# A change to a kernel

A Trainium2 kernel in raw Bass. Each change is traced through the code before it is run; then its result is given, and at the end why.

## The inputs

From the reference program:

~~~python
kernel_name = 'mk_adaln_d2_jaxref_r8_e86b7f'
~~~

The reference program's inputs, by name, type and shape:

~~~text
L0_attn_x: float32 [8, 1024, 128]
L0_attn_Wq: float32 [512, 128]
L0_attn_Wk: float32 [512, 128]
L0_attn_Wv: float32 [1024, 128]
L0_ffn_w_q: float32 [128, 2048]
L0_ffn_bn_gamma: float32 [2048]
L0_ffn_bn_beta: float32 [2048]
L0_ffn_keys: float32 [8, 32, 2, 128]
L0_ffn_down_embed: float32 [1024, 128]
L0_ffn_up_embed: float32 [1024, 128]
L0_c: float32 [8, 128]
L0_wmod: float32 [128, 768]
L1_attn_W_qkva: float32 [384, 128]
L1_attn_gamma: float32 [128]
L1_ffn_W_r: float32 [128, 128]
L1_ffn_W_k: float32 [128, 128]
L1_ffn_W_v: float32 [128, 128]
L1_ffn_mu_r: float32 [128]
L1_ffn_mu_k: float32 [128]
L1_c: float32 [8, 128]
L1_wmod: float32 [128, 768]
~~~

## The kernel

This version passes the check below. Parts that the changes do not touch are left out, as marked.

~~~python
from contextlib import ExitStack
import concourse.bass as bass
from concourse import mybir
P = 128
B, N, D = 8, 1024, 128
TB = N // P
TT = B * TB
H, R = 8, 64
G = 16
NK, TOPK = 32, 8
LAG, DEEP = 5, 8
ROW_STEPS = (3, 4, 5, 6, 7, 8, 11, 12)
OUT_0, OUT_1, WEIGHTS, MAXIMA = 2, 9, 13, 14
LOW_LAG = 2
LN_EPS, BN_EPS, NORM_EPS = 1e-5, 1e-5, 1e-12
HALF = N // 2
ALU = mybir.AluOpType
ACT = mybir.ActivationFunctionType
AX = mybir.AxisListType
# ... lines 20 to 25 stand in the diff
    ap = ap.unsqueeze(axis)
    shape = list(ap.shape)
    shape[axis] = count
    return ap.broadcast_to(shape)
class Chain:
    def __init__(self, eng, sem, base):
        self.eng, self.sem, self.base, self.n = eng, sem, base, 0
# ... lines 33 to 36 left out
def build_modulation(nc, tag, cT, wmod, small_ident, mod, first_cols, last_gate, ones, banks):
    with ExitStack() as ctx:
        c_sb = ctx.enter_context(nc.sbuf_tensor(f"c_sb{tag}", [P, B], F32))
        w_sb = ctx.enter_context(nc.sbuf_tensor(f"wmod_sb{tag}", [P, 6 * D], F32))
        e_sb = ctx.enter_context(nc.sbuf_tensor(f"e_sb{tag}", [P, 3, B], F32))
        id_sb = ctx.enter_context(nc.sbuf_tensor(f"small_ident{tag}", [B, B], F32))
        pick = ctx.enter_context(nc.sbuf_tensor(f"pick{tag}", [B, B, P], F32))
        rows = ctx.enter_context(nc.sbuf_tensor(f"mod_rows{tag}", [B, 6 * D], F32))
# ... lines 45 to 57 left out
        def part(k):
            return slice(k * 384, (k + 1) * 384)
        @block.sync
        def _(sp):
            sp.dma_start(c_sb[:], cT).then_inc(loaded, 16)
            sp.dma_start(id_sb[:], small_ident).then_inc(loaded, 16)
            sp.dma_start(w_sb[:], wmod).then_inc(loaded, 16)
        @block.scalar
        def _(act):
            act.wait_ge(loaded, 48)
            nc.scalar.activation(e_sb[:, 0, :], c_sb[:], ACT.Exp, scale=-1.0).then_inc(exp_done, 1)
            for b in range(B):
                act.wait_ge(bank_full, 2 * b + 1)
                nc.scalar.activation(mod[:, 0:3, b, :], banks[b % 2][:, 0:384].rearrange("p (j d) -> p j d", j=3), ACT.Copy).then_inc(low_read, 1)
        @block.tensor
        def _(pe):
            pe.wait_ge(loaded, 48)
            pe.wait_ge(silu_ready, 1)
            for k in range(2):
                mm = nc.tensor.matmul(banks[0][0:B, k * 512:k * 512 + 384], e_sb[:, 1, :], w_sb[:, part(k)], start=True, stop=True)
            mm.then_inc(rows_full, 1)
            for j in range(2):
                mm = nc.tensor.matmul(banks[1][:, j * B:(j + 1) * B], w_sb[:, j * D:(j + 1) * D], e_sb[:, 1, :], start=True, stop=True)
            mm.then_inc(cols_full, 1)
            pe.wait_ge(rows_ready, 1)
            pe.wait_ge(cols_read, 2)
            for b in range(B):
# ... lines 85 to 87 left out
                for k in range(2):
                    nc.tensor.matmul(banks[b % 2][:, k * 512:k * 512 + 384], pick[:, b, :], rows[:, part(k)], start=True, stop=True).then_inc(bank_full, 1)
        @block.vector
        def _(dve):
# ... lines 92 to 97 left out
            nc.vector.tensor_tensor(e_sb[:, 1, :], e_sb[:, 2, :], c_sb[:], ALU.mult).then_inc(silu_ready, 1)
# ... lines 99 to 114 left out
            for j in range(2):
                nc.vector.tensor_scalar(first_cols[:, j], banks[1][:, j * B:(j + 1) * B], float(j), None, ALU.add).then_inc(cols_read, 1)
# ... lines 117 to 122 left out
def build_attention(nc, x_dram, w_qk, wv, xt, mod, first_cols, ident, ident_dram, half_neg, bank2, ring, obank, x_scratch):
    with ExitStack() as ctx:
        def sb(name, shape, dt=F32):
            return ctx.enter_context(nc.sbuf_tensor(name, shape, dt))
        def sem(name):
            return ctx.enter_context(nc.semaphore(name))
# ... lines 129 to 197 left out
        turns = sem("turns")
        primed = [hT_f_ready, lo_ready, w_ready, rows_maxed, neg_ready, *st_free, o_read, ring_o_read]
        def iteration_uses(b, h):
            g, last = b * H + h, b == B - 1
            more = not (last and h == H - 1)
# ... lines 203 to 327 left out
        def _(act):
            def wait_full(b, at):
                act.wait_ge(ring_full[bank_of(at)], filled(at))
            def turned_h(b, ahead):
                for k in range(2):
                    at = located(b, "t", ahead, k)
                    wait_full(b, at)
                    for dst, ready in ((hT_h, hT_h_ready), (hT_f, hT_f_ready)):
                        nc.scalar.activation(dst[:, k * HALF:(k + 1) * HALF], ring[bank_of(at)][:], ACT.Identity,
                                             bias=first_cols[:, 0, b + ahead:b + ahead + 1], scale=first_cols[:, 1, b + ahead:b + ahead + 1]).then_inc(ready, 1)
# ... lines 338 to 376 left out
            def body(b, first, last):
                for h in range(H):
                    more = not (last and h == H - 1)
# ... lines 380 to 403 left out
        def _(dve):
# ... lines 405 to 437 left out
            def second_norm(link, n, b):
# ... lines 439 to 455 left out
                else:
# ... lines 457 to 460 left out
                    nc.vector.tensor_tensor(xt[:, tiles], centred[:, four], spread(mod[:, 3, b], 1, 4), ALU.add).then_inc(h2_ready, 1)
            def gated_values(b, part):
# ... lines 463 to 465 left out
                nc.vector.tensor_tensor(wv_gated[:, two], wv_sb[:, two], spread(mod[:, 2, b], 1, 2), ALU.mult).then_inc(wv_ready, 1)
# ... lines 467 to 473 left out
            def q_and_k(b, h):
# ... lines 475 to 477 left out
                for k in range(2):
# ... lines 479 to 481 left out
                    nc.vector.tensor_tensor(q_lm[s][0:R, cols], bank[0:R, :], q_hh[s][0:R, cols].bitcast(F32), ALU.subtract).then_inc(lo_ready, 1)
                    nc.vector.tensor_tensor(k_hl[s][R:P, cols], bank[R:P, :], k_hl[s][0:R, cols].bitcast(F32), ALU.subtract).then_inc(lo_ready, 1)
            def fine_h(b):
                for k in range(2):
# ... lines 486 to 488 left out
                    nc.vector.tensor_tensor(hT_l[:, cols], hT_f[:, cols], hT_h[:, cols].bitcast(F32), ALU.subtract).then_inc(hT_l_ready, 1)
# ... lines 490 to 521 left out
            def body(b, first, last):
                for h in range(H):
                    g, more = b * H + h, not (last and h == H - 1)
# ... lines 525 to 555 left out
            nc.vector.tensor_tensor(w_qk_l[:], w_qk_sb[:], w_qk_h[:].bitcast(F32), ALU.subtract).then_inc(w_split, 1)
# ... lines 557 to 574 left out
        def _(pe):
# ... lines 576 to 578 left out
            def take(b, at):
                if at >= 2:
                    sem_, count = released(at - 2)
                    pe.wait_ge(sem_, count + 1)
# ... lines 583 to 585 left out
            def turn_h(b, ahead):
                for k in range(2):
# ... lines 588 to 590 left out
                    for i in range(4):
                        mm = nc.tensor.transpose(bank[:, i * P:(i + 1) * P], x1_next[:, 4 * k + i, :], ident[:])
# ... lines 593 to 616 left out
            def turn_max(b, h):
                pe.wait_ge(max_ready, b * H + h + 1)
                for k in range(2):
                    at = located(b, "r", h, k)
                    bank = take(b, at)
                    for i in range(4):
                        mm = nc.tensor.matmul(bank[0:1, i * P:(i + 1) * P], row_max[:, 4 * k + i:4 * k + i + 1], ident_r[:], start=True, stop=True)
# ... lines 624 to 645 left out
            def outputs(b, h, half):
# ... lines 647 to 651 left out
                for j in (3, 0, 1, 2):
                    out = bank[:, 0:D + 1] if j == 3 else obank[half][:, j * (D + 1):(j + 1) * (D + 1)]
                    mm = nc.tensor.matmul(out, sums[half][:, j * P:(j + 1) * P], w_out[h % 2][:], start=True, stop=True)
                    if j == 3:
                        give(at, mm)
                mm.then_inc(o_full, 1)
            def body(b, first, last):
                for h in range(H):
                    more = not (last and h == H - 1)
                    for s in range(2 * TB):
                        scores(b, h, s)
                        if s in ROW_STEPS and more:
# ... lines 664 to 669 left out
                        if s == WEIGHTS and more:
# ... lines 671 to 673 left out
                        if s == MAXIMA and more:
# ... lines 675 to 682 left out
            turn_max(0, 0)
            q_and_k(0, 1, 0)
            batches(body)
            for s in range(LAG):
                product(B - 1, H - 1, step_before(s, LAG)[1])
# ... lines 688 to 694 stand in the diff
        def sb(name, shape, dt=F32):
            return ctx.enter_context(nc.sbuf_tensor(name, shape, dt))
        def sem(name):
            return ctx.enter_context(nc.semaphore(name))
        wq_sb = sb("pk_wq", [P, G, P])
        wqT = sb("pk_wqT", [P, G, D])
        keysT = sb("keysT", [P, G, NK])
        keys_s = sb("keys_scaled", [P, G, NK])
        gamma = sb("pk_gamma", [P, G])
        beta = sb("pk_beta", [P, G])
        tile_sum = sb("tile_sum", [P, D])
# ... lines 706 to 715 stand in the diff
        sum_done = sem("pk_sum")
        mean_ready = sem("pk_mean")
        hc_ready = sem("pk_hc")
        gram_done = sem("pk_gram")
        cov_ready = sem("pk_cov")
# ... lines 721 to 726 left out
        steps = sem("pk_steps")
        block = ctx.enter_context(nc.Block())
        @block.sync
        def _(sp):
            for dst, src in ((wq_sb, "w_q"), (wqT, "w_qT"), (keysT, "keysT"), (gamma, "bn_gamma"), (beta, "bn_beta")):
# ... lines 732 to 742 stand in the diff
        @block.gpsimd
        def _(pool):
            pool.wait_ge(var_ready, 1)
            nc.gpsimd.tensor_tensor(var[:, 2, :], var[:, 1, :], half_neg[:, 0:G], ALU.pow).then_inc(rstd_ready, 1)
        @block.vector
        def _(dve):
            link = Chain(dve, steps, 0)
            nc.vector.tensor_reduce(tile_sum[:], hc[:].rearrange("p t d -> p d t"), AX.X, ALU.add).then_inc(tile_sum_ready, 1)
            dve.wait_ge(sum_done, 1)
            nc.vector.tensor_scalar(mean_b[:], banks[0][:, 0:D], 1.0 / ntok, None, ALU.mult).then_inc(mean_ready, 1)
            dve.wait_ge(mean_ready, 1)
            for b in range(B):
                tiles = slice(b * TB, (b + 1) * TB)
                nc.vector.tensor_tensor(hc[:, tiles, :], hc[:, tiles, :], spread(mean_b[:], 1, TB), ALU.subtract).then_inc(hc_ready, 1)
# ... lines 757 to 763 stand in the diff
                groups = slice(4 * k, 4 * k + 4)
                dve.wait_ge(wc_full, k + 1)
                nc.vector.tensor_tensor(prod[:], banks[2 + k % 2][:].rearrange("p (g d) -> p g d", g=4), wqT[:, groups, :], ALU.mult).then_inc(wc_read, 1)
                dve.wait_ge(wc_read, k + 1)
                link(nc.vector.tensor_reduce(var[:, 0, groups], prod[:], AX.X, ALU.add))
            nc.vector.tensor_scalar(var[:, 1, :], var[:, 0, :], BN_EPS, None, ALU.add).then_inc(var_ready, 1)
            dve.wait_ge(rstd_ready, 1)
            link(nc.vector.tensor_tensor(var[:, 3, :], var[:, 2, :], gamma[:], ALU.mult))
            nc.vector.tensor_tensor(keys_s[:], keysT[:], spread(var[:, 3, :], 2, NK), ALU.mult).then_inc(keys_ready, 1)
# ... lines 773 to 778 stand in the diff
            pe.wait_ge(tile_sum_ready, 1)
            nc.tensor.matmul(banks[0][:, 0:D], ones[:], tile_sum[:], start=True, stop=True).then_inc(sum_done, 1)
# ... lines 781 to 787 stand in the diff
                if t % TB == 0:
                    pe.wait_ge(hc_ready, t // TB + 1)
                mm = nc.tensor.matmul(banks[0][:, 0:D], hc[:, t, :], hc[:, t, :], start=(t == 0), stop=(t == TT - 1))
            mm.then_inc(gram_done, 1)
            pe.wait_ge(cov_ready, 1)
            for k in range(4):
                if k >= 2:
                    pe.wait_ge(wc_read, k - 1)
                for g in range(4):
                    mm = nc.tensor.matmul(banks[2 + k % 2][:, g * D:(g + 1) * D], wq_sb[:, 4 * k + g, :], cov[:], start=True, stop=True)
                mm.then_inc(wc_full, 1)
            pe.wait_ge(keys_ready, 1)
            for g in range(G):
                mm = nc.tensor.matmul(wide[:, g * NK:(g + 1) * NK], wqT[:, g, :], keys_s[:, g, :], start=True, stop=True)
# ... lines 802 to 810 stand in the diff
        def sem(name):
            return ctx.enter_context(nc.semaphore(name))
        low_hot = sb("low_hot", [P, P, P], F16)
        hcT = sb("hcT", [P, 2 * P])
        hT = sb("pk_hT", [P, 2 * P])
        act_g = sb("act_g", [P, 8, 2 * P])
        z = sb("z", [P, 8, 2, P])
        sims = sb("sims", [P, 2, 2, H, NK])
# ... lines 819 to 821 left out
        slot_ids = sb("slot_ids", [P, SLOTS, 2 * H], F16)
        best = sb("best", [P, 2 * H, TOPK])
        best_i = sb("best_i", [P, 2, TOPK, H], U16)
        hot = sb("hot", [P, SLOTS, P], F16)
        chosen_u = sb("chosen_u", [P, 3, P], U32)
        to_turn = sb("to_turn", [P, 3, P])
        expd = sb("expd", [P, 2 * H, TOPK])
        tot = sb("tot", [P, 2, 2 * H])
        ids = sb("ids", [P, 2, P, 2], F16)
# ... lines 831 to 836 stand in the diff
        stage_ready = sem("ex_stage")
        x_back = sem("ex_x_back")
        turns = sem("ex_turns")
        apart = sem("ex_apart")
        steps = sem("ex_steps")
# ... lines 842 to 844 left out
        sims_full = sem("ex_sims_full")
        sims_read = sem("ex_sims_read")
# ... lines 847 to 849 left out
        cast_done = sem("ex_cast")
        weights_ready = sem("ex_weights")
        turned = sem("ex_turned")
        ids_ready = sem("ex_ids")
        coarse_ready = sem("ex_coarse")
        fine_ready = sem("ex_fine")
        hots_ready = sem("ex_hots")
        g_full = sem("ex_g_full")
        g_ready = sem("ex_g_ready")
        w_full = sem("ex_w_full")
        z_ready = sem("ex_z")
        out_full = sem("ex_out_full")
        out_read = sem("ex_out_read")
        sim_bank = [banks[2], banks[3]]
        turn_bank, h_bank = banks[0], banks[1]
        block = ctx.enter_context(nc.Block())
        @block.sync
        def _(sp):
            sp.dma_start(x2[:], x_scratch).then_inc(x_back, 16)
            for dst, src in later_loads:
                sp.dma_start(dst[:], src).then_inc(x_back, 16)
            sp.wait_ge(x_back, 16 + 16 * len(later_loads))
        @block.scalar
        def _(act):
            def front(u):
                act.wait_ge(turned_h, u + 1)
                nc.scalar.activation(hcT[:], h_bank[:, 0:2 * P], ACT.Copy).then_inc(hcT_ready, 1)
                for q in range(2):
                    act.wait_ge(sims_full, 2 * u + q + 1)
                    nc.scalar.activation(sims[:, q].rearrange("p s h k -> p (s h k)"), sim_bank[q][:], ACT.Copy).then_inc(sims_read, 1)
            def uncentred(u):
                nc.scalar.activation(hT[:], h_bank[:, 0:2 * P], ACT.Identity, bias=mean_col[:]).then_inc(hT_ready, 1)
            def exponentials(u):
                act.wait_ge(less_max, u + 1)
# ... lines 884 to 899 stand in the diff
            nc.scalar.sem_inc(out_read, 1)
            front(0)
# ... lines 902 to 924 stand in the diff
            x_top, y_top = top[:, 0], top[:, 1]
            x_id, y_id = (top_i[:, s].rearrange("p g k -> p k g") for s in range(2))
            def front(u, base):
                link = Chain(dve, steps, base)
                dve.wait_ge(sims_read, 2 * u + 2)
                nc.vector.sem_inc(apart, 1)
# ... lines 931 to 935 left out
                nc.vector.sem_inc(apart, 1)
# ... lines 937 to 940 left out
                nc.vector.tensor_tensor(cand[:, :, 0:8], spread(x_top[:, :, 0], 2, 8), y_top, ALU.add)
                nc.vector.tensor_tensor(cand[:, :, 8:12], spread(x_top[:, :, 1], 2, 4), y_top[:, :, 0:4], ALU.add)
                nc.vector.tensor_tensor(cand[:, :, 12:16].rearrange("p g (a b) -> p g a b", a=2), spread(x_top[:, :, 2:4], 3, 2), spread(y_top[:, :, 0:2], 2, 2), ALU.add)
                link(nc.vector.tensor_tensor(cand[:, :, 16:20], x_top[:, :, 4:8], spread(y_top[:, :, 0], 2, 4), ALU.add))
                nc.vector.sem_inc(apart, 1)
                for g in range(2 * H):
                    nc.vector.max(best[:, g, :], cand[:, g, :])
                for at, a, n in ((0, 0, 8), (8, 1, 4), (12, 2, 2), (14, 3, 2)):
                    nc.vector.scalar_tensor_tensor(slot_ids[:, at:at + n, :], spread(x_id[:, a, :], 1, n), float(NK), y_id[:, 0:n, :], ALU.mult, ALU.add)
                link(nc.vector.scalar_tensor_tensor(slot_ids[:, 16:20, :], x_id[:, 4:8, :], float(NK), spread(y_id[:, 0, :], 1, 4), ALU.mult, ALU.add))
                nc.vector.tensor_tensor(expd[:], best[:], spread(best[:, :, 0], 2, TOPK), ALU.subtract).then_inc(less_max, 1)
                nc.vector.sem_inc(apart, 1)
# ... lines 953 to 955 left out
                link(nc.vector.tensor_tensor(hot[:], spread(best_i[:].rearrange("p q k h -> p (q k h)"), 1, SLOTS), slot_iota[:], ALU.is_equal))
                hot4 = hot[:].rearrange("p s (q k h) -> p (s q) k h", q=2, k=TOPK)
                link(nc.vector.tensor_tensor(hot4, hot4, spread(slot_ids[:].rearrange("p s (q h) -> p (s q) h", q=2), 2, TOPK), ALU.mult))
                dve.wait_ge(exp_done, u + 1)
                nc.vector.sem_inc(apart, 1)
# ... lines 961 to 968 left out
                link(nc.vector.tensor_tensor(chosen_u[:, 0, :], hot[:, 0], hot[:, 4], ALU.add))
                nc.vector.tensor_scalar(chosen_u[:, 1, :], chosen_u[:, 0, :], 127, None, ALU.bitwise_and).then_inc(steps, 1)
                link.n += 1
                nc.vector.tensor_scalar(chosen_u[:, 2, :], chosen_u[:, 0, :], 7, None, ALU.logical_shift_right).then_inc(split_ready, 1)
                nc.vector.tensor_tensor(to_turn[:, 2, :].rearrange("p (q k h) -> p q h k", q=2, k=TOPK), expd[:].rearrange("p (q h) k -> p q h k", q=2),
                                        spread(tot[:, 1, :].rearrange("p (q h) -> p q h", q=2), 3, TOPK), ALU.mult).then_inc(weights_ready, 1)
# ... lines 975 to 983 stand in the diff
                dve.wait_ge(coarse_ready, u + 1)
                nc.vector.scalar_tensor_tensor(parts[:, 1], spread(turn_bank[:, 256:384], 2, 2), W_SCALE, parts[:, 0], ALU.mult, ALU.subtract).then_inc(fine_ready, 1)
                dve.wait_ge(fine_ready, u + 1)
                dve.wait_ge(steps, base + link.n)
                for part in range(2):
                    last = nc.vector.tensor_tensor(value_hot[:, :, part, :].rearrange("p t (m j) -> p t m j", j=2),
                                                   high_hot[:].rearrange("p t (m j) -> p t m j", j=2), spread(parts[:, part], 2, 4), ALU.mult)
                last.then_inc(hots_ready, 1)
                return link.n
            def weigh(u):
                dve.wait_ge(g_ready, 2 * u + 2)
                for k in range(2):
                    tok = slice(64 * k, 64 * k + 64)
                    dve.wait_ge(w_full, 4 * u + 2 * k + 2)
                    for q in range(2):
                        w = wide[q][:, 512 * k:512 * k + 512].rearrange("p (t e) -> p e t", e=8)
                        nc.vector.tensor_tensor(z[:, :, q, tok], w, act_g[:, :, q * P + 64 * k:q * P + 64 * k + 64], ALU.mult).then_inc(z_ready, 1)
            n_front = front(0, 0)
            n_all = n_front + STEPS_HOTS
            with dve.Fori(0, PAIRS - 1) as u:
# ... lines 1004 to 1008 left out
            one_hots(PAIRS - 1, (PAIRS - 1) * n_all + n_front)
            weigh(PAIRS - 1)
        @block.tensor
        def _(pe):
            def front(u):
                if not (isinstance(u, int) and u == 0):
                    pe.wait_ge(hT_ready, u)
                for q in range(2):
                    src = hc[:, 2 * u + q, :] if isinstance(u, int) else hc_stage[:, q, :]
                    mm = nc.tensor.transpose(h_bank[:, q * P:(q + 1) * P], src, ident[:])
                mm.then_inc(turned_h, 1)
                pe.wait_ge(hcT_ready, u + 1)
                if not (isinstance(u, int) and u == 0):
# ... lines 1022 to 1038 stand in the diff
                    mm = nc.tensor.transpose(turn_bank[:, s * P:(s + 1) * P], to_turn[:, s, :], ident[:])
                mm.then_inc(turned, 1)
            def expert_weights(u):
# ... lines 1042 to 1047 stand in the diff
                            mm = nc.tensor.matmul(wide[q][:, 8 * t:8 * t + 8], low_hot[rows, t, :], value_hot[rows, t, part, :],
                                                  start=(part == 0), stop=(part == 1))
                            if t % 64 == 63 and part == 1:
                                mm.then_inc(w_full, 1)
            def combine(u):
                pe.wait_ge(z_ready, 4 * u + 4)
                if not (isinstance(u, int) and u == PAIRS - 1):
                    pe.wait_ge(coarse_ready, u + 2)
                    pe.wait_ge(fine_ready, u + 2)
# ... lines 1057 to 1083 stand in the diff
            combine(PAIRS - 1)
        @block.gpsimd
        def _(pool):
            def stage(u):
# ... lines 1088 to 1104 stand in the diff
            return ctx.enter_context(nc.sbuf_tensor(name, shape, dt))
        def sem(name):
            return ctx.enter_context(nc.semaphore(name))
        silu = sb("l1_silu", [P, 2, B])
        silu_rows = sb("l1_silu_rows", [P, B, P])
# ... lines 1110 to 1181 left out
        def some(b, k):
# ... lines 1183 to 1187 left out
        def _(sp):
            for b in range(B):
                for k in range(2):
                    sp.wait_ge(x_ready, 2 * b + k + 1)
                    sp.dma_start(out[:, some(b, k), :], x2[:, some(b, k), :]).then_inc(stored, 16)
            sp.wait_ge(stored, 32 * B)
        @block.gpsimd
        def _(pool):
            def first_rstd(b):
                pool.wait_ge(var1_ready, b + 1)
                nc.gpsimd.tensor_tensor(rstd[:, 0], var[:, 0], half_neg[:, 0:TB], ALU.pow).then_inc(rstd1_ready, 1)
            def norm_root(b):
                pool.wait_ge(floored_ready, b + 1)
                nc.gpsimd.tensor_tensor(r_norm[:], floored[:], half_neg[:, 0:TB], ALU.pow).then_inc(r_norm_ready, 1)
            def second_rstd(b):
                pool.wait_ge(var2_ready, b + 1)
                nc.gpsimd.tensor_tensor(rstd[:, 1], var[:, 1], half_neg[:, 0:TB], ALU.pow).then_inc(rstd2_ready, 1)
# ... lines 1205 to 1212 left out
        def _(act):
            def modulation():
                nc.scalar.activation(silu[:, 0], c_sb[:], ACT.Sigmoid).then_inc(sig_done, 1)
                act.wait_ge(silu_ready, 1)
                nc.scalar.activation(silu_rows[:], spread(silu[:, 1], 2, P), ACT.Copy).then_inc(silu_rows_ready, 1)
            def modulation_rows():
                for n, bank in enumerate([ring[0], ring[1], obank[0], obank[1]]):
                    act.wait_ge(rows_full, n + 1)
                    nc.scalar.activation(mod_rows[:, 2 * n:2 * n + 2], bank[:].rearrange("p (b j d) -> p b j d", b=2, j=2), ACT.Copy).then_inc(rows_ready, 1)
# ... lines 1222 to 1239 left out
            def turned_units(b):
                for k in range(2):
                    act.wait_ge(turned, 2 * b + k + 1)
                    nc.scalar.activation(xnT[:, half(k)], ring[k][:], ACT.Copy, scale=gamma_s[:]).then_inc(xnT_ready, 1)
# ... lines 1244 to 1252 left out
            def shifted_h(b):
                for k in range(2):
                    act.wait_ge(mix_turned, 2 * b + k + 1)
                    nc.scalar.activation(shifted[:, 1 + k * HALF:1 + (k + 1) * HALF], obank[k][:], ACT.Identity,
                                         bias=channels(mix_shift, b), scale=channels(mix_scale, b)).then_inc(shifted_ready, 1)
            def gates(b, k):
                act.wait_ge(k_full, 2 * b + k + 1)
                nc.scalar.activation(kact[:, half(k)], obank[0][:], ACT.Relu).then_inc(relu_ready, 1)
# ... lines 1261 to 1293 left out
        def _(dve):
# ... lines 1295 to 1324 left out
            def scan(b, k):
# ... lines 1326 to 1329 left out
                nc.vector.scalar_tensor_tensor(y[:, half(k)], scanned[:, half(k)], channels(gate_a, b), wide[0][:, half(k)], ALU.mult, ALU.mult).then_inc(y_ready, 1)
            def add_scanned(b, k):
                dve.wait_ge(y_back, 2 * b + k + 1)
                nc.vector.tensor_tensor(x2[:, some(b, k)], x2[:, some(b, k)], ring[k][:].rearrange("p (t d) -> p t d", t=4), ALU.add).then_inc(x_scanned, 1)
# ... lines 1334 to 1341 left out
            def gated(b, k):
                dve.wait_ge(v_full, 2 * b + k + 1)
                nc.vector.scalar_tensor_tensor(rgate[:, half(k)], rgate[:, half(k)], channels(gate_b, b), obank[k][:], ALU.mult, ALU.mult).then_inc(rv_ready, 1)
            def add_mixed(b, k):
                dve.wait_ge(rv_back, 2 * b + k + 1)
                nc.vector.tensor_tensor(x2[:, some(b, k)], x2[:, some(b, k)], obank[k][:].rearrange("p (t d) -> p t d", t=4), ALU.add).then_inc(x_ready, 1)
            def weights():
                nc.vector.memset(shifted[:, 0:1], 0.0).then_inc(weights_ready, 1)
                nc.vector.tensor_scalar(gamma_s[:], cols[:, 0:1], float(D) ** 0.5, None, ALU.mult).then_inc(weights_ready, 1)
                for i in range(2):
                    nc.vector.tensor_scalar(w_now[:, i], w_rkv[:, i], cols[:, 1 + i:2 + i], None, ALU.mult).then_inc(weights_ready, 1)
                dve.wait_ge(weights_ready, 4)
                nc.vector.tensor_tensor(w_prev[:], w_rkv[:, 0:2], w_now[:], ALU.subtract).then_inc(weights_ready, 1)
            def modulation_cols():
# ... lines 1356 to 1362 left out
                nc.vector.scalar_tensor_tensor(gates, gate_tmp[:, 0], -1.0, gate_tmp[:, 1], ALU.add, ALU.mult).then_inc(cols_ready, 1)
# ... lines 1364 to 1366 left out
            nc.vector.tensor_tensor(silu[:, 1], silu[:, 0], c_sb[:], ALU.mult).then_inc(silu_ready, 1)
# ... lines 1368 to 1405 left out
        def _(pe):
            def turn(bank, src):
                for i in range(4):
                    mm = nc.tensor.transpose(bank[:, i * P:(i + 1) * P], src(i), ident[:])
                return mm
            def modulation():
                pe.wait_ge(silu_ready, 1)
                for j in range(4):
                    mm = nc.tensor.matmul(wide[0][:, j * B:(j + 1) * B], wmod[:, (2 + j) * D:(3 + j) * D], silu[:, 1], start=True, stop=True)
                mm.then_inc(cols_full, 1)
                pe.wait_ge(silu_rows_ready, 1)
                for n, bank in enumerate([ring[0], ring[1], obank[0], obank[1]]):
                    for i in range(2):
                        mm = nc.tensor.matmul(bank[:, i * 2 * D:(i + 1) * 2 * D], silu_rows[:, 2 * n + i], wmod[:, 0:2 * D], start=True, stop=True)
                    mm.then_inc(rows_full, 1)
# ... lines 1421 to 1489 left out
def build(nc, args, out):
    with ExitStack() as ctx:
        def sb(name, shape, dt=F32):
            return ctx.enter_context(nc.sbuf_tensor(name, shape, dt))
        bank2 = [ctx.enter_context(nc.psum_tensor(f"bank2_{i}", [P, N], F32)) for i in range(2)]
        ring = [ctx.enter_context(nc.psum_tensor(f"ring{i}", [P, 512], F32)) for i in range(2)]
        obank = [ctx.enter_context(nc.psum_tensor(f"obank{i}", [P, 512], F32)) for i in range(2)]
        xt = sb("xt", [P, TT, D])
        gate0 = sb("gate0", [P, B, D])
        ident = sb("ident_sb", [P, P])
# ... lines 1500 to 1506 stand in the diff
            build_modulation(nc, 0, args["c0"], args["wmod0"], args["ident"][0:B, 0:B], mod, first_cols, gate0, ones, bank2)
            build_attention(nc, args["x"], args["w_qk"], args["wv"], xt, mod, first_cols, ident, args["ident"], half_neg,
                            bank2, ring, obank, out)
        x2 = sb("x2", [P, TT, D])
# ... lines 1511 to 1515 left out
        later_loads = [(c1, args["c1"]), (wmod1, args["wmod1"]), (w_qkva, args["w_qkva"]), (w_rkv, args["w_rkv"]), (cols, args["cols"])]
        with ExitStack() as experts:
            def ex(name, shape, dt=F32):
                return experts.enter_context(nc.sbuf_tensor(name, shape, dt))
            count = ex("count", [P, P])
            low_iota = ex("low_iota", [P, P], F16)
# ... lines 1522 to 1533 stand in the diff
    from concourse import mybir
    from concourse.bass_utils import run_bass_kernel_spmd as run
    a = {k: np.asarray(v) for k, v in inputs.items()}
    lay = {
        "x": a["L0_attn_x"].reshape(64, 128, 128).transpose(1, 0, 2),
        "w_qk": np.concatenate([a["L0_attn_Wq"].reshape(8, 64, 128), a["L0_attn_Wk"].reshape(8, 64, 128)], axis=1).transpose(2, 0, 1),
        "wv": a["L0_attn_Wv"].reshape(8, 128, 128).transpose(2, 0, 1),
# ... lines 1541 to 1545 left out
        "w_rkv": np.stack([a["L1_ffn_W_r"].T, a["L1_ffn_W_k"].T, a["L1_ffn_W_v"].T], axis=1),
        "cols": np.stack([a["L1_attn_gamma"], a["L1_ffn_mu_r"], a["L1_ffn_mu_k"]], axis=1),
        "w_q": a["L0_ffn_w_q"].reshape(128, 16, 128),
        "w_qT": a["L0_ffn_w_q"].reshape(128, 16, 128).transpose(2, 1, 0),
        "keysT": a["L0_ffn_keys"].transpose(3, 2, 0, 1).reshape(128, 16, 32),
        "bn_gamma": a["L0_ffn_bn_gamma"].reshape(16, 128).T,
        "bn_beta": a["L0_ffn_bn_beta"].reshape(16, 128).T,
        "downT": a["L0_ffn_down_embed"].T,
# ... lines 1554 to 1559 stand in the diff
    for name, v in lay.items():
        v = np.ascontiguousarray(v)
        arrays[f"in_{name}"] = v
        args[name] = nc.dram_tensor(f"in_{name}", v.shape, mybir.dt.from_np(v.dtype), kind="ExternalInput").ap()
    out = nc.dram_tensor("out_x", (128, 64, 128), mybir.dt.float32, kind="ExternalOutput").ap()
    build(nc, args, out)
    r = run(nc, [arrays], core_ids=[0])
    return r.results[0]["out_x"].transpose(1, 0, 2).reshape(8, 1024, 128)
~~~

## The check

Each version is built for the chip and then run in the instruction-level simulator with its race detector on. The run must end, and the outputs must be finite and agree with the reference within bounds. A version can fail by a data race, a semaphore race, a deadlock, NaN or inf, wrong values, a read of memory that it has not written, or a refusal by the build. The simulator fills memory that was never written with NaN and refuses most reads of bytes that still belong to an earlier tile. The race detector takes semaphore waits and drains, with what follows from them, as order. Queue order serves between TensorE's matmuls and transposes, except in the row-tile case below; on another engine it does not order a compute instruction's write after an earlier compute instruction's read, whatever the distance. It also counts as data races, when nothing orders them, two engines on one PSUM bank and 32-partition quadrant, reads included; two matmuls from different row tiles of one tiling mode into one bank and quadrant; and two Pool instructions in which different Q7 cores both read or both write the same 16 partitions, the cores being counted from each operand's start partition. A wait on an engine's compute instruction covers its earlier compute instructions. Most reads of SBUF or PSUM bytes last written under another tensor's name are refused, padding included.

## Change 1, to the kernel above

~~~diff
--- before.py
+++ after.py
@@ -20,6 +20,7 @@
 F32 = mybir.dt.float32
 F32R = mybir.dt.float32r
 F16 = mybir.dt.float16
+BF16 = mybir.dt.bfloat16
 U16 = mybir.dt.uint16
 U32 = mybir.dt.uint32
 def spread(ap, axis, count):
@@ -688,7 +689,7 @@
                 if s == 2:
                     outputs(B - 1, H - 1, 0)
             outputs(B - 1, H - 1, 1)
-def build_product_key_table(nc, a, hc, ones, half_neg, ident, banks, wide, w_eff, sim_bias, mean_col,
+def build_product_key_table(nc, a, hc, ones, half_neg, ident, banks, wide, w_eff, sim_bias, three_ones, mean_col,
                             expert_loads, count, low_iota, high_iota, slot_iota, gate0):
     ntok = TT * P
     with ExitStack() as ctx:
@@ -706,10 +707,12 @@
         mean_b = sb("mean_b", [P, D])
         cov = sb("cov", [P, D])
         prod = sb("pk_prod", [P, 4, D])
+        bias_left = sb("bias_left", [P, 2, G * NK])
         var = sb("pk_var", [P, 4, G])
         loaded = sem("pk_loaded")
         experts_loaded = sem("pk_experts_loaded")
         consts_made = sem("pk_consts_made")
+        ones_made = sem("pk_ones_made")
         var_ready = sem("pk_var_ready")
         rstd_ready = sem("pk_rstd")
         tile_sum_ready = sem("pk_tile_sum")
@@ -732,11 +735,11 @@
                 sp.dma_start(dst[:], a[src]).then_inc(loaded, 16)
             for dst, src in expert_loads:
                 sp.dma_start(dst[:], a[src]).then_inc(experts_loaded, 16)
-            sp.wait_ge(experts_loaded, 48)
+            sp.wait_ge(experts_loaded, 64)
         @block.scalar
         def _(act):
             nc.scalar.activation(gate0[:], gate0[:], ACT.Copy, scale=1.0 / W_SCALE).then_inc(gate_scaled, 1)
-            act.wait_ge(experts_loaded, 48)
+            act.wait_ge(experts_loaded, 64)
             nc.scalar.activation(low_iota[:], count[:], ACT.Copy).then_inc(consts_made, 1)
             nc.scalar.activation(high_iota[:], count[:, 0:8], ACT.Copy).then_inc(consts_made, 1)
             nc.scalar.activation(slot_iota[:], spread(count[:, 0:SLOTS], 2, P), ACT.Copy).then_inc(consts_made, 1)
@@ -757,7 +760,16 @@
             dve.wait_ge(sum_done, 2)
             link(nc.vector.tensor_scalar(mean_col[:], banks[1][:, 0:1], 1.0 / ntok, None, ALU.mult))
             dve.wait_ge(bias_done, 1)
-            link(nc.vector.tensor_copy(sim_bias[:], wide[0:1, 512:1024]))
+            bias = wide[:, 512:1024]
+            link(nc.vector.tensor_copy(sim_bias[:], bias[0:96]))
+            link(nc.vector.tensor_tensor(bias_left[0:96, 0], bias[0:96], sim_bias[:], ALU.subtract))
+            link(nc.vector.tensor_copy(sim_bias[32:64], bias_left[32:64, 0]))
+            link(nc.vector.tensor_copy(sim_bias[64:96], bias_left[64:96, 0]))
+            link(nc.vector.tensor_tensor(bias_left[64:96, 1], bias_left[64:96, 0], sim_bias[64:96], ALU.subtract))
+            link(nc.vector.tensor_copy(sim_bias[64:96], bias_left[64:96, 1]))
+            link(nc.vector.memset(three_ones[:], 0.0))
+            for r in range(3):
+                nc.vector.memset(three_ones[32 * r:32 * r + 1, :], 1.0).then_inc(ones_made, 1)
             dve.wait_ge(gram_done, 1)
             nc.vector.tensor_scalar(cov[:], banks[0][:, 0:D], 1.0 / ntok, None, ALU.mult).then_inc(cov_ready, 1)
             for k in range(4):
@@ -773,6 +785,7 @@
             dve.wait_ge(tables_done, 1)
             link(nc.vector.tensor_copy(w_eff[:], wide[:, 0:512]))
             dve.wait_ge(consts_made, 3)
+            dve.wait_ge(ones_made, 3)
             dve.wait_ge(gate_scaled, 1)
         @block.tensor
         def _(pe):
@@ -781,7 +794,7 @@
             nc.tensor.matmul(banks[1][:, 0:1], tile_sum[:], ones[:, 0:1], start=True, stop=True).then_inc(sum_done, 1)
             pe.wait_ge(loaded, 80)
             for g in range(G):
-                mm = nc.tensor.matmul(wide[0:1, 512 + g * NK:512 + (g + 1) * NK], beta[:, g:g + 1], keysT[:, g, :], start=True, stop=True)
+                mm = nc.tensor.matmul(wide[:, 512 + g * NK:512 + (g + 1) * NK], spread(beta[:, g], 1, P), keysT[:, g, :], start=True, stop=True)
             mm.then_inc(bias_done, 1)
             pe.wait_ge(mean_ready, 1)
             for t in range(TT):
@@ -802,9 +815,14 @@
             mm.then_inc(tables_done, 1)
 PAIRS = TT // 2
 STEPS_HOTS = 1
+SHARE = 32
+CODES = 3 * SHARE + 1
+PARTS = P // SHARE - 1
+BLOCKS = PARTS * SHARE // 4
+GELU_AT, SUMS_AT, NEXT_AT = (6, 10), 19, 19
 SLOTS = 20
 W_SCALE = 32768.0
-def build_experts(nc, x2, x_scratch, hc, ident, ones, banks, wide, w_eff, sim_bias, mean_col, low_iota, high_iota, slot_iota, downT, up, gate0, later_loads):
+def build_experts(nc, x2, x_scratch, hc, ident, ones, banks, wide, w_eff, sim_bias, three_ones, mean_col, low_iota, high_iota, slot_iota, downT, up, hot_rule, gate0, later_loads):
     with ExitStack() as ctx:
         def sb(name, shape, dt=F32):
             return ctx.enter_context(nc.sbuf_tensor(name, shape, dt))
@@ -831,6 +849,12 @@
         parts = sb("parts", [P, 2, P, 2], F16)
         high_hot = sb("high_hot", [P, P, 8], F16)
         value_hot = sb("value_hot", [P, P, 2, 8], F16)
+        low_less = sb("low_less", [P, P])
+        codes = sb("codes", [CODES, PARTS, P], F16)
+        code_ready = sem("ex_code_ready")
+        codes_made = sem("ex_codes_made")
+        lows_full = sem("ex_lows_full")
+        lows_read = sem("ex_lows_read")
         up_gated = sb("up_gated", [P, 8, D])
         gated_ready = sem("ex_gated")
         hc_stage = sb("hc_stage", [P, 2, D])
@@ -884,16 +908,36 @@
                 nc.scalar.activation(expd[:], expd[:], ACT.Exp).then_inc(exp_done, 1)
             def split_ids(u):
                 act.wait_ge(split_ready, u + 1)
+                if not (isinstance(u, int) and u == 0):
+                    act.wait_ge(code_ready, 2 * PARTS * u)
                 nc.scalar.activation(to_turn[:, 0:2, :], chosen_u[:, 1:3, :], ACT.Copy).then_inc(cast_done, 1)
+                nc.scalar.activation(low_less[:], chosen_u[:, 1, :], ACT.Copy, bias=-127.0).then_inc(cast_done, 1)
             def turned_ids(u):
                 act.wait_ge(turned, u + 1)
-                nc.scalar.activation(ids[:], spread(turn_bank[:, 0:256].rearrange("p (s t) -> p s t", s=2), 3, 2), ACT.Copy).then_inc(ids_ready, 1)
+                nc.scalar.activation(ids[:, 0, 0:SHARE], spread(turn_bank[:, 0:SHARE], 2, 2), ACT.Copy).then_inc(ids_ready, 1)
+                nc.scalar.activation(ids[:, 1], spread(turn_bank[:, 128:256], 2, 2), ACT.Copy).then_inc(ids_ready, 1)
                 nc.scalar.activation(parts[:, 0], spread(turn_bank[:, 256:384], 2, 2), ACT.Copy, scale=W_SCALE).then_inc(coarse_ready, 1)
-            def activations(u):
-                for k in range(2):
-                    act.wait_ge(g_full, 2 * u + k + 1)
-                    nc.scalar.activation(act_g[:, 4 * k:4 * k + 4, :], wide[k][:].rearrange("p (e t) -> p e t", e=4),
-                                         ACT.Gelu_apprx_tanh).then_inc(g_ready, 1)
+            def activations(u, k):
+                act.wait_ge(g_full, 2 * u + k + 1)
+                nc.scalar.activation(act_g[:, 4 * k:4 * k + 4, :], wide[k][:].rearrange("p (e t) -> p e t", e=4),
+                                     ACT.Gelu_apprx_tanh).then_inc(g_ready, 1)
+            def lows(u, begin, end):
+                for j in range(begin, end):
+                    if j == 0 and not (isinstance(u, int) and u == 0):
+                        act.wait_ge(w_full, 4 * u)
+                    act.wait_ge(lows_full, BLOCKS * u + j + 1)
+                    first = SHARE + 4 * j
+                    nc.scalar.activation(low_hot[:, first:first + 4, :], sim_bank[j % 2][:].rearrange("p (t m) -> p t m", t=4), ACT.Relu).then_inc(lows_read, 1)
+            def middle(u, more):
+                split_ids(u)
+                turned_ids(u)
+                lows(u, 0, GELU_AT[0])
+                activations(u, 0)
+                lows(u, *GELU_AT)
+                activations(u, 1)
+                if more:
+                    uncentred(u + 1)
+                lows(u, GELU_AT[1], SUMS_AT)
             def back(u):
                 act.wait_ge(out_full, u + 1)
                 nc.scalar.activation(x2[:, bass.ds(2 * u, 2), :], turn_bank[:, 0:256].rearrange("p (q d) -> p q d", q=2), ACT.Copy).then_inc(out_read, 1)
@@ -902,23 +946,18 @@
             uncentred(0)
             exponentials(0)
             front(1)
-            split_ids(0)
-            turned_ids(0)
-            activations(0)
-            uncentred(1)
+            middle(0, True)
+            lows(0, SUMS_AT, BLOCKS)
             with act.Fori(0, PAIRS - 2) as u:
                 exponentials(u + 1)
                 front(u + 2)
-                split_ids(u + 1)
-                turned_ids(u + 1)
-                activations(u + 1)
-                uncentred(u + 2)
+                middle(u + 1, True)
                 back(u)
+                lows(u + 1, SUMS_AT, BLOCKS)
             exponentials(PAIRS - 1)
-            split_ids(PAIRS - 1)
-            turned_ids(PAIRS - 1)
-            activations(PAIRS - 1)
+            middle(PAIRS - 1, False)
             back(PAIRS - 2)
+            lows(PAIRS - 1, SUMS_AT, BLOCKS)
             back(PAIRS - 1)
         @block.vector
         def _(dve):
@@ -975,9 +1014,10 @@
                 return link.n
             def one_hots(u, base):
                 link = Chain(dve, steps, base)
-                dve.wait_ge(ids_ready, u + 1)
-                nc.vector.tensor_tensor(low_hot[:].rearrange("p t (m j) -> p t m j", j=2), spread(ids[:, 0], 2, P // 2),
-                                        spread(low_iota[:].rearrange("p (m j) -> p m j", j=2), 1, P), ALU.is_equal).then_inc(hots_ready, 1)
+                dve.wait_ge(ids_ready, 2 * u + 1)
+                nc.vector.tensor_tensor(low_hot[:, 0:SHARE].rearrange("p t (m j) -> p t m j", j=2), spread(ids[:, 0, 0:SHARE], 2, P // 2),
+                                        spread(low_iota[:].rearrange("p (m j) -> p m j", j=2), 1, SHARE), ALU.is_equal).then_inc(hots_ready, 1)
+                dve.wait_ge(ids_ready, 2 * u + 2)
                 nc.vector.tensor_tensor(high_hot[:].rearrange("p t (m j) -> p t m j", j=2), spread(ids[:, 1], 2, 4),
                                         spread(high_iota[:].rearrange("p (m j) -> p m j", j=2), 1, P), ALU.is_equal).then_inc(steps, 1)
                 link.n += 1
@@ -1022,17 +1062,35 @@
                     pe.wait_ge(sims_read, 2 * u)
                 for q in range(2):
                     nc.tensor.matmul(sim_bank[q][:], hcT[:, q * P:(q + 1) * P], w_eff[:], start=True, stop=False)
-                    nc.tensor.matmul(sim_bank[q][:], ones[0:1, :], sim_bias[:], start=False, stop=True).then_inc(sims_full, 1)
+                    nc.tensor.matmul(sim_bank[q][:], three_ones[:], sim_bias[:], start=False, stop=True).then_inc(sims_full, 1)
+            def low_square(u, j):
+                if j < 2:
+                    later = isinstance(u, int) and u == PAIRS - 1
+                    pe.wait_ge(sims_read, 2 * u + (2 if later else 4))
+                if j >= 2:
+                    pe.wait_ge(lows_read, BLOCKS * u + j - 1)
+                elif not (isinstance(u, int) and u == 0):
+                    pe.wait_ge(lows_read, BLOCKS * u)
+                part, at = j // (SHARE // 4), j % (SHARE // 4)
+                if at == 0:
+                    pe.wait_ge(code_ready, 2 * PARTS * u + 2 * part + 2)
+                nc.tensor.matmul(sim_bank[j % 2][:], codes[:, part, :], hot_rule[:, 512 * at:512 * at + 512], start=True, stop=True).then_inc(lows_full, 1)
             def activations(u):
+                low_square(u, 0)
+                low_square(u, 1)
                 pe.wait_ge(hT_ready, u + 1)
+                if not (isinstance(u, int) and u == 0):
+                    pe.wait_ge(z_ready, 4 * u)
                 for k in range(2):
                     for e in range(4):
                         col = (4 * k + e) * P
                         mm = nc.tensor.matmul(wide[k][:, e * 2 * P:(e + 1) * 2 * P], downT[:, col:col + P], hT[:], start=True, stop=True)
-                    mm.then_inc(g_full, 1)
+                        if e == 3:
+                            mm.then_inc(g_full, 1)
+                        low_square(u, 2 + 4 * k + e)
             def turn(u):
                 pe.wait_ge(weights_ready, u + 1)
-                pe.wait_ge(cast_done, u + 1)
+                pe.wait_ge(cast_done, 2 * u + 1)
                 if not (isinstance(u, int) and u == 0):
                     pe.wait_ge(out_read, u)
                 for s in range(3):
@@ -1042,6 +1100,10 @@
                 pe.wait_ge(hots_ready, 2 * u + 2)
                 pe.wait_ge(g_ready, 2 * u + 2)
                 for t in range(P):
+                    if t < SHARE and t % 6 == 0 and NEXT_AT + t // 6 < BLOCKS:
+                        low_square(u, NEXT_AT + t // 6)
+                    if t >= SHARE and t % 16 == 0:
+                        pe.wait_ge(lows_read, BLOCKS * u + (t - SHARE + 16) // 4)
                     for part in range(2):
                         for q in range(2):
                             rows = slice(64 * q, 64 * q + 64)
@@ -1057,27 +1119,33 @@
                 else:
                     pe.wait_ge(out_read, u + 1)
                 pe.wait_ge(gated_ready, u + 1)
+                more = not (isinstance(u, int) and u == PAIRS - 1)
                 for q in range(2):
                     nc.tensor.matmul(turn_bank[:, q * D:(q + 1) * D], ident[:], x2[:, 2 * u + q, :], start=True, stop=False)
                     for e in range(8):
                         mm = nc.tensor.matmul(turn_bank[:, q * D:(q + 1) * D], z[:, e, q, :], up_gated[:, e, :], start=False, stop=(e == 7))
+                        n = GELU_AT[1] + 4 * q + e // 2
+                        if more and e % 2 == 0 and n < NEXT_AT:
+                            low_square(u + 1, n)
+                if more:
+                    low_square(u + 1, NEXT_AT - 1)
                 mm.then_inc(out_full, 1)
             front(0)
             front(1)
             turn(0)
             activations(0)
+            for j in range(GELU_AT[1], NEXT_AT):
+                low_square(0, j)
             pe.wait_ge(x_back, 16 + 16 * len(later_loads))
             with pe.Fori(0, PAIRS - 2) as u:
                 expert_weights(u)
                 pe.wait_ge(stage_ready, u + 1)
                 front(u + 2)
                 turn(u + 1)
-                pe.wait_ge(z_ready, 4 * u + 4)
                 activations(u + 1)
                 combine(u)
             expert_weights(PAIRS - 2)
             turn(PAIRS - 1)
-            pe.wait_ge(z_ready, 4 * PAIRS - 4)
             activations(PAIRS - 1)
             combine(PAIRS - 2)
             expert_weights(PAIRS - 1)
@@ -1088,17 +1156,37 @@
                 pool.wait_ge(turned_h, u + 1)
                 nc.gpsimd.sem_inc(turns, 1)
                 nc.gpsimd.tensor_copy(hc_stage[:], hc[:, bass.ds(2 * u + 2, 2), :]).then_inc(stage_ready, 1)
+                pool.wait_ge(stage_ready, u)
             def gate_up(b):
                 gate = gate0[:, bass.ds(b, 1), :].rearrange("p o d -> p (o d)")
                 nc.gpsimd.tensor_tensor(up_gated[:], up[:], spread(gate, 1, 8), ALU.mult).then_inc(gated_ready, 4)
+                pool.wait_ge(gated_ready, 4 * b + 4)
+            def rows_of_codes(u):
+                pool.wait_ge(cast_done, 2 * u + 2)
+                for part in range(PARTS):
+                    if not (isinstance(u, int) and u == 0):
+                        pool.wait_ge(lows_full, BLOCKS * u - BLOCKS + (part + 1) * (SHARE // 4))
+                    nc.gpsimd.sem_inc(turns, 1)
+                    some = slice(SHARE * (part + 1), SHARE * (part + 2))
+                    nc.gpsimd.tensor_tensor(codes[0:SHARE, part, :], to_turn[some, 0, :], low_less[some, :], ALU.mult).then_inc(code_ready, 1)
+                    pool.wait_ge(code_ready, 2 * PARTS * u + 2 * part + 1)
+                    nc.gpsimd.sem_inc(turns, 1)
+                    nc.gpsimd.tensor_copy(codes[SHARE:2 * SHARE, part, :], to_turn[some, 0, :]).then_inc(code_ready, 1)
+                    pool.wait_ge(code_ready, 2 * PARTS * u + 2 * part + 2)
+            nc.gpsimd.memset(codes[:], 1.0).then_inc(codes_made, 1)
+            pool.wait_ge(codes_made, 1)
             gate_up(0)
             stage(1)
+            rows_of_codes(0)
             with pool.Fori(0, B - 1) as b:
                 for i in range(4):
                     stage(4 * b + 2 + i)
+                    rows_of_codes(4 * b + 1 + i)
                 pool.wait_ge(out_full, 4 * b + 4)
                 gate_up(b + 1)
             stage(PAIRS - 2)
+            for u in range(PAIRS - 3, PAIRS):
+                rows_of_codes(u)
 def build_second_layer(nc, x2, c_sb, wmod, w_qkva, w_rkv, cols, ident, half_neg, ring, obank, wide, out):
     with ExitStack() as ctx:
         def sb(name, shape, dt=F32):
@@ -1500,7 +1588,8 @@
         ones = sb("ones", [P, P])
         half_neg = sb("half_neg", [P, TT])
         w_eff = sb("w_eff", [P, G * NK])
-        sim_bias = sb("sim_bias", [1, G * NK])
+        sim_bias = sb("sim_bias", [96, G * NK], BF16)
+        three_ones = sb("three_ones", [96, P], BF16)
         mean_col = sb("mean_col", [P, 1])
         banks = ring + obank
         with nc.sbuf_tensor("mod0", [P, 5, B, D], F32) as mod, nc.sbuf_tensor("first_cols", [P, 2, B], F32) as first_cols:
@@ -1522,12 +1611,21 @@
             high_iota = ex("high_iota", [P, 8], F16)
             slot_iota = ex("slot_iota", [P, SLOTS, P], F16)
             downT, up = ex("downT", [P, 8 * D]), ex("up", [P, 8, D])
-            loads = ((count, "count"), (downT, "downT"), (up, "up"))
-            build_product_key_table(nc, args, xt, ones, half_neg, ident, banks, bank2[0], w_eff, sim_bias, mean_col,
+            hot_rule = ex("hot_rule", [CODES, SHARE * P], F16)
+            loads = ((count, "count"), (downT, "downT"), (up, "up"), (hot_rule, "hot_rule"))
+            build_product_key_table(nc, args, xt, ones, half_neg, ident, banks, bank2[0], w_eff, sim_bias, three_ones, mean_col,
                                     loads, count, low_iota, high_iota, slot_iota, gate0)
-            build_experts(nc, x2, out, xt, ident, ones, banks, bank2, w_eff, sim_bias, mean_col, low_iota, high_iota, slot_iota, downT, up,
+            build_experts(nc, x2, out, xt, ident, ones, banks, bank2, w_eff, sim_bias, three_ones, mean_col, low_iota, high_iota, slot_iota, downT, up, hot_rule,
                           gate0, later_loads)
         build_second_layer(nc, x2, c1, wmod1, w_qkva, w_rkv, cols, ident, half_neg, ring, obank, bank2, out)
+def lay_hot_rule(np):
+    m, same = np.arange(P), np.eye(SHARE)[:, :, None]
+    rule = np.zeros((CODES, SHARE, P))
+    rule[0:SHARE] = -same
+    rule[SHARE:2 * SHARE] = same * (2 * m - 127)
+    rule[2 * SHARE] = -(m * m // 128 * 128)
+    rule[3 * SHARE] = 1 - m * m % 128
+    return rule.reshape(CODES, SHARE * P).astype(np.float16)
 def kernel(**inputs):
     import numpy as np
     import concourse.bacc as bacc
@@ -1554,6 +1652,7 @@
         "up": a["L0_ffn_up_embed"].reshape(8, 128, 128).transpose(1, 0, 2),
         "count": np.broadcast_to(np.arange(128, dtype=np.float32), (128, 128)),
         "ident": np.eye(128, dtype=np.float32),
+        "hot_rule": lay_hot_rule(np),
     }
     nc = bacc.Bacc("TRN2", target_bir_lowering=False, num_devices=1)
     arrays, args = {}, {}
~~~

### Trace

1. Hunks in diff order.
 - BF16 is added, and `three_ones` joins the signatures.
 - Key table: `bias_left` [P,2,512] and `ones_made` are new; `experts_loaded` goes 48→64; `sim_bias` becomes 96 bf16 rows; the bias matmul fills all 128 rows of `wide[:, 512:1024]`.
 - Constants: SHARE 32, CODES 97, PARTS 3, BLOCKS 24.
 - Experts: `low_less`, `codes` and four semaphores are new. ACT gets `lows` and `middle`. `cast_done` and `ids_ready` now rise by 2 per pair. DVE writes only `low_hot[:, 0:32]`.
 - PE gets `low_square` into the two sim banks, inside activations, combine and expert_weights. The z_ready wait moves into activations.
 - Pool gets `rows_of_codes` and more waits.
 - `hot_rule` is a new input.

2. Bias. `sim_bias[:]` takes bf16(bias) on rows 0-95. Rows 32-63 then take bf16(left), and rows 64-95 take the rest after two terms. `three_ones` is zeroed, and rows 0, 32 and 64 are set to 1. K=96 therefore sums three bf16 pieces, about 24 bits. All rows of both operands are written. The DVE slices start at 0, 32 or 64, and no instruction takes two SBUF inputs from different quadrants. The subtract has one PSUM input, which the Trainium skill's PSUM page permits. The memsets are waited for by `ones_made` 3. The bias sits in the second bank of `wide`; the later table matmuls use columns 0:512, another bank.

3. Is the rule arithmetic right? Rows 0-31 give −low(low−127), rows 32-63 give low(2m−127), and rows 64 and 96 give −m²+1 in two parts. Rows 65-95 of the rule are zero, while `codes` there holds 1.0. The sum is 1−(low−m)², and Relu leaves 1 at equality and 0 elsewhere. Exactness in f16: |low(low−127)| ≤ 63·64 = 4032 and is always even, so it is exact below 4096. 126·128 is exact too. Indexing: j=8·part+at covers tokens 32+4j..35+4j, which matches `first = SHARE + 4 * j`.

4. Which low squares are issued? activations: 0, 1, then 2+4k+e = 2..9. combine: 10+4q+e//2 for even e = 10..17, then 18. expert_weights: t=0,6,12,18,24 give 19..23, and t=30 gives 24, which is skipped. That is 24 per pair. The prologue supplies 10..18 for pair 0. ACT reads 0-5, 6-9, 10-18 and 19-23.

5. Do the sim banks collide? For j≥2, PE waits `lows_read` at 24u+j−1, so square j−2 has been read. For j<2 it waits 24u, and `sims_read` 2u+4 covers front(u+1); for u=31 it is 64, the full total. Does front(u+2) overwrite unread squares? expert_weights(u) at t=112 waits 24u+(112−32+16)/4 = 24u+24, so all of pair u has been read before front(u+2). Closed.

6. low_hot. PE reads t≥32 after those waits: at t=32 the count is 4, covering tokens 32-47, exactly the next sixteen. ACT rewrites only after `w_full` 4u, which is all of pair u−1 (4 increments per pair). DVE writes t<32, disjoint bytes. The DVE main-loop body is left out; the step base of the final `one_hots` indicates one_hots(u), front(u+1), weigh(u), and weigh waits on the final w_full.

7. Counts. `cast_done`: PE waits 2u+1, the to_turn cast; Pool waits 2u+2, which includes low_less. `ids_ready`: DVE waits 2u+1 then 2u+2. Does DVE overwrite chosen_u before the low_less read? one_hots(u) waits on an ACT instruction issued later than both casts, so it is ordered. ACT rewrites to_turn and low_less after `code_ready` 6u, the end of rows_of_codes(u−1).

8. Pool. The Trainium skill's GPSIMD page says consecutive Pool instructions are no barrier between cores. Reading to_turn[32:64] starts core 0 at partition 32, unlike stage, where core 2 served it. Each stage is now followed by a wait of `stage_ready` u; stage(1) gives 1 and stage(30) gives 30. gate_up waits 4b+4, memset waits codes_made 1, and each codes instruction waits for its own count, ending at 6u+6. Every neighbour is therefore ordered. The overwrite of part p waits `lows_full` 24(u−1)+8(p+1). Pairs covered: 0, 1..28, 29..31.

9. Deadlock, Pool against PE. rows_of_codes(s−1) follows stage(s), which needs front(s); front(s) precedes activations(s−1) on PE. Its lows_full needs squares of s−2 through 23, issued in expert_weights(s−2) before front(s). split_ids(s−1) needs rows_of_codes(s−2), which lies before stage(s). Does gate_up hold it? It waits out_full 4b+4, from combine(4b+3), whose squares belong to pair 4b+4; those codes are made at i=3, before that wait. No cycle.

10. Deadlock, ACT against PE. PE square 8 needs lows 6 read. ACT reaches lows 6 after Gelu k=0, whose g_full is attached at e=3 before square 5. Square 12 needs lows 10, after Gelu k=1 and an uncentred; g_full for k=1 precedes square 9. combine issues through 18 before out_full completes, and ACT's back comes after lows 18. lows 19-23 come next and feed expert_weights(u+1), needing nothing from a later DVE step. For the last pair, back(30) precedes lows(31,19..), and back(31) is last. `mm.then_inc(out_full, 1)` still marks the last product, because low_square leaves `mm` alone.

11. z_ready. activations(u) waits 4u before the first `wide` write: the loop form is 4u+4 and the last is 124, the same as the removed lines. The squares ahead of it touch only sim banks.

12. Operands and space. `hot_rule` is loaded under its own name, and four loads make 64. `ACT.Copy` with an immediate bias fits the engine's scale-and-add. The codes matmul has K=97, N=512, one bank. SBUF grows by about 9 KiB in the expert phase; a rough sum gives under 195 KB of about 208 KiB.

13. The riskiest new access is the sim banks shared between scores and squares, closed by `pe.wait_ge(lows_read, BLOCKS * u + (t - SHARE + 16) // 4)` and the `sims_read` wait. No fault was found; a pass is forecast, with residual doubt in the unprinted lines.

Verdict before the run: it passes the check (chance of passing: 82 in 100).

### Result

The version passed the check. It also gave the right result on a Trainium2 chip.

## Why change 1 passed

A near version failed with a data race:

~~~text
RaceCondition: Serialization hazard (Pool instruction with Q7 core 2 reading SBUF partitions 32-47 then Pool instruction with Q7 core 0 reading SBUF partitions 32-47): the earlier instruction is Pool instruction #1249 and engine Pool is only synchronized with Pool instructions through #1247 when the current instruction issues; two Q7 cores both reading, or both writing, the same 16 SBUF partitions at the same time can corrupt data and hang the Pool engine (seen on trn2 hardware). Make the Pool engine wait for the earlier instruction's completion before it issues the current one.
Earlier instruction:
[cut]
~~~

From that version to this one:

~~~diff
--- before.py
+++ after.py
@@ -1157,7 +1157,9 @@
                 nc.gpsimd.sem_inc(turns, 1)
                 nc.gpsimd.tensor_copy(hc_stage[:], hc[:, bass.ds(2 * u + 2, 2), :]).then_inc(stage_ready, 1)
+                pool.wait_ge(stage_ready, u)
             def gate_up(b):
                 gate = gate0[:, bass.ds(b, 1), :].rearrange("p o d -> p (o d)")
                 nc.gpsimd.tensor_tensor(up_gated[:], up[:], spread(gate, 1, 8), ALU.mult).then_inc(gated_ready, 4)
+                pool.wait_ge(gated_ready, 4 * b + 4)
             def rows_of_codes(u):
                 pool.wait_ge(cast_done, 2 * u + 2)
@@ -1168,9 +1170,12 @@
                     some = slice(SHARE * (part + 1), SHARE * (part + 2))
                     nc.gpsimd.tensor_tensor(codes[0:SHARE, part, :], to_turn[some, 0, :], low_less[some, :], ALU.mult).then_inc(code_ready, 1)
+                    pool.wait_ge(code_ready, 2 * PARTS * u + 2 * part + 1)
+                    nc.gpsimd.sem_inc(turns, 1)
                     nc.gpsimd.tensor_copy(codes[SHARE:2 * SHARE, part, :], to_turn[some, 0, :]).then_inc(code_ready, 1)
+                    pool.wait_ge(code_ready, 2 * PARTS * u + 2 * part + 2)
             nc.gpsimd.memset(codes[:], 1.0).then_inc(codes_made, 1)
+            pool.wait_ge(codes_made, 1)
             gate_up(0)
             stage(1)
-            pool.wait_ge(codes_made, 1)
             rows_of_codes(0)
             with pool.Fori(0, B - 1) as b:
~~~

The easiest place to break is Pool. `stage` and `gate_up` read operands that start at partition 0, so core 2 reads partitions 32-47. In `rows_of_codes`, part 0 reads `to_turn[some, 0, :]` from partition 32, so core 0 reads the same partitions. The deciding rule, from the check and the message: two Pool instructions whose different cores both read the same 16 partitions must be ordered. The GPSIMD page adds that consecutive Pool instructions are no barrier between cores.

The wait on `cast_done` gives no such order, since ACT's casts do not depend on Pool's latest copy. This version adds `pool.wait_ge(stage_ready, u)` after each copy and `pool.wait_ge(gated_ready, 4 * b + 4)` after each gate multiply.

The near version lacks both. Its message gives exactly core 2, then core 0, on partitions 32-47. The pair is not named: the earlier one is likely a `stage` copy or `gate_up`, the later likely the first codes multiply of a part 0.

In the opposite direction, the copy into `codes[SHARE:2 * SHARE, part, :]` has core 0 writing partitions 32-47, and the next `stage` has core 2 writing them in `hc_stage`. The wait for `2 * PARTS * u + 2 * part + 2` closes that; its absence alone was not run.

The trace in hindsight. The forecast was right. Step 8 decided it: it saw core 0 begin at partition 32 where core 2 served `stage`, and recounted the waits correctly (`stage_ready` 1 to 30, `gated_ready` 4b+4, `code_ready` up to 6u+6).

Step 10 has one false clause: "combine issues through 18 before out_full completes". The increment sits on the last product, which is issued before square 18; only squares 10 to 17 precede it. No cycle follows.

Step 13 called the sim banks the riskiest access; the near run shows the Pool order was a real one.

Step 6 inferred the left-out DVE loop order from a step base, and step 12's total under 195 KB rested on left-out lines. The pass settles both doubts only as far as the build and this run go.

To carry over. When a change adds Pool instructions whose operands start at a partition other than 0, map each operand's cores from its own start and look for a completion wait between them and the start-0 Pool instructions before and after.
